# A change to a kernel

A Trainium2 kernel in raw Bass. Each change is traced through the code before it is run; then its result is given, and at the end why.

## The inputs

From the reference program:

~~~python
kernel_name = 'mk_flamingo_gated_d4_seqx_r8_9e8736'
~~~

The reference program's inputs, by name, type and shape:

~~~text
x: float32 [16, 64, 128]
ctx_1024: float32 [16, 64, 128]
itok_BxS_8_8191: int32 [16, 64]
itok_BxS2_1_8191: int32 [16, 64]
mask_BxSxS2_if1: int32 [16, 64, 64]
mask_BxS2_bk0: bool [16, 64]
g_xattn: float32 [4]
g_ffn: float32 [4]
L0_xattn_W: float32 [128, 256]
L0_xattn_b: float32 [128]
L0_ffn_Wq: float32 [128, 256]
L0_ffn_bq: float32 [256]
L0_ffn_bn_gamma: float32 [32]
L0_ffn_bn_beta: float32 [32]
L0_ffn_sub_key0: float32 [32, 16]
L0_ffn_sub_key1: float32 [32, 16]
L0_ffn_expert_down: float32 [128, 128]
L0_ffn_expert_up: float32 [128, 128]
L1_xattn_W_q: float32 [128, 128]
L1_xattn_W_k: float32 [128, 128]
L1_xattn_W_v: float32 [128, 128]
L1_xattn_W_o: float32 [128, 128]
L1_ffn_rW1: float32 [64, 128]
L1_ffn_rb1: float32 [64]
L1_ffn_ln_g: float32 [64]
L1_ffn_ln_b: float32 [64]
L1_ffn_rW2: float32 [8, 64]
L1_ffn_rb2: float32 [8]
L1_ffn_qW: float32 [8, 128, 128]
L1_ffn_qb: float32 [8, 128]
L1_ffn_kW: float32 [8, 128, 128]
L1_ffn_kb: float32 [8, 128]
L1_ffn_vW: float32 [8, 128, 128]
L1_ffn_vb: float32 [8, 128]
L1_ffn_oW: float32 [8, 128, 128]
L1_ffn_ob: float32 [8, 128]
L2_xattn_Wq: float32 [128, 128]
L2_xattn_Wk: float32 [128, 128]
L2_xattn_Wv: float32 [128, 128]
L2_xattn_Wo: float32 [128, 128]
L2_ffn_gate_w: float32 [16, 128]
L2_ffn_w1: float32 [16, 64, 128]
L2_ffn_w3: float32 [16, 64, 128]
L2_ffn_w2: float32 [16, 128, 64]
L2_ffn_sw1: float32 [64, 128]
L2_ffn_sw3: float32 [64, 128]
L2_ffn_sw2: float32 [128, 64]
L3_xattn_ln_x_g: float32 [128]
L3_xattn_ln_x_b: float32 [128]
L3_xattn_ln_l_g: float32 [128]
L3_xattn_ln_l_b: float32 [128]
L3_xattn_q_gamma: float32 [64]
L3_xattn_k_gamma: float32 [64]
L3_xattn_W_q: float32 [128, 128]
L3_xattn_W_kv: float32 [128, 256]
L3_xattn_W_out: float32 [128, 128]
L3_xattn_b_out: float32 [128]
L3_ffn_fast_b: float32 [16, 16]
L3_ffn_w_fc: float32 [512, 128]
L3_ffn_w_proj: float32 [128, 512]
L3_ffn_u: float32 [512, 16]
L3_ffn_v: float32 [16, 128]
L3_ffn_gate: float32 []
~~~

## The kernel

This version passes the check below. Parts that the changes do not touch are left out, as marked.

~~~python
from contextlib import ExitStack
import numpy as np
import concourse.bass as bass
from concourse import mybir
F32 = mybir.dt.float32
I32 = mybir.dt.int32
BF16 = mybir.dt.bfloat16
ACT = mybir.ActivationFunctionType
ALU = mybir.AluOpType
AX = mybir.AxisListType
P = 128
BATCH, SEQ, DIM = 16, 64, 128
TOKENS = BATCH * SEQ
# ... lines 14 to 31 left out
RING_Q, RING_V = 8, 5
PAIRS_H = HEADS // 2
# ... lines 34 to 57 left out
def build(nc, d_x, d_ctx, d_ctxt, d_pack, d_gates, d_qpos, d_kpos, d_mask, d_keep, d_out):
    ctx = ExitStack()
    with ctx:
        def sb(name, cols, dt=F32):
            return ctx.enter_context(nc.sbuf_tensor(name, [P, cols], dt))
        def sem(name):
            return ctx.enter_context(nc.semaphore(name))
        bank = [ctx.enter_context(nc.psum_tensor(f"bank{i}", [P, HALF], F32)) for i in range(8)]
        pack = sb("pack", PACK_COLS)
        def W(name, a=0, n=None, rows=P):
            at, width = OFFSET[name]
            return pack[0:rows, at + a:at + a + (width if n is None else n)]
# ... lines 70 to 72 left out
        CT = sb("ctxT", TOKENS)
# ... lines 74 to 76 left out
        QT = sb("QT", RING_Q * P)
# ... lines 78 to 85 left out
        rstd = sb("rstd", TILES)
# ... lines 87 to 107 left out
        MV = mv[:, :].rearrange("p (t c) -> p t c", c=2)
# ... lines 109 to 122 left out
        std_ready = sem("std_ready")
# ... lines 124 to 144 left out
        def half_rstd_pool(g, n, j):
            half = slice(4 * j, 4 * j + 4)
            g.wait_ge(var_ready, 2 * n + j + 1)
            g.tensor_scalar(shifted[:, half], MV[:, half, 1], EPS, None, ALU.add).then_inc(own_pool, 1)
            g.wait_ge(own_pool, 2 * n + j + 2)
            g.tensor_tensor(rstd[:, half], shifted[:, half], minus_half[:, 0:4], ALU.pow).then_inc(std_ready, 1)
        def norm_pool(g, n):
            for j in range(2):
                half_rstd_pool(g, n, j)
            g.wait_ge(std_ready, 2 * n + 2)
# ... lines 155 to 169 left out
        def add_to_x(v, k, half, src):
            xs = X[:, HALF * half:HALF * half + HALF]
            return v.scalar_tensor_tensor(xs, src, gate[:, k:k + 1], xs, ALU.mult, ALU.add)
        CS = small[:, 0:BATCH]
        CSB = SCR[:, 0:TOKENS]
        def half_moments_vector(v, o, j):
# ... lines 176 to 178 left out
            for t in range(4 * j, 4 * j + 4):
                ins = v.bn_aggr(MV[:, t, :], STATS[:, t, :])
            ins.then_inc(var_ready, 1)
        def half_scaled_vector(v, n, j):
            v.wait_ge(std_ready, 2 * n + j + 1)
            for t in range(4 * j, 4 * j + 4):
                v.tensor_scalar(h_tile(t), x_tile(t), MV[:, t, 0:1], rstd[:, t:t + 1], ALU.subtract, ALU.mult)\
# ... lines 186 to 201 left out
        def context_mean_vector(v, o):
            v.wait_ge(in_ctx, 16)
            o.link(v.tensor_reduce(CS, CT[:, :].rearrange("p (b s) -> p b s", b=BATCH), AX.X, ALU.add))
# ... lines 205 to 280 left out
            pe.wait_ge(b_kept, 2)
            pe.matmul(bank[5][0:RANK, :], W("b_fb", rows=RANK), W("b_ut", rows=RANK), start=True, stop=True)\
                .then_inc(b_sum, 1)
            pe.matmul(bank[6][:, :], W("ones"), wabs, start=True, stop=True).then_inc(b_sum, 1)
            for c in range(CHUNKS):
                ins = pe.matmul(bank[7][:, 0:P], W("ones"), pabs[:, P * c:P * c + P], start=(c == 0), stop=(c == 3))
            ins.then_inc(b_sum, 1)
        def weights_fast_tensor(pe):
            pe.wait_ge(b_kept, 5)
            pe.matmul(bank[7][:, :], W("b_v", rows=RANK), t1, start=True, stop=True).then_inc(b_sum, 1)
        def weights_sums_scalar(a):
            a.wait_ge(b_sum, 1)
            a.copy(t1, bank[5][0:RANK, :]).then_inc(b_kept, 1)
            a.wait_ge(b_sum, 2)
            a.wait_ge(pk_keys, 3)
            a.copy(wsum, bank[6][:, :]).then_inc(b_kept, 1)
            a.wait_ge(b_sum, 3)
            a.copy(psum, bank[7][:, 0:P]).then_inc(b_kept, 1)
        def weights_fast_scalar(a):
# ... lines 300 to 306 stand in the diff
            v.wait_ge(in_small, 16 * 3)
            o.link(v.tensor_copy(qposf[:, :], qpos[:, :]))
            o.link(v.tensor_scalar(MADD[:, :], mask, 0.0, MASKED, ALU.is_equal, ALU.mult))
            for t in range(TILES):
                here = slice(SEQ * t, SEQ * t + SEQ)
                v.scalar_tensor_tensor(ND[:, here], kpos[:, here], qposf[:, t:t + 1], MADD[:, here],
                                       ALU.subtract, ALU.add)
        def l0f_keys_vector(v, o):
            v.wait_ge(pk_keysum, 1)
            v.tensor_scalar(knorm, bank[2][:, 0:2 * PK_KEYS], 1e-24, None, ALU.max).then_inc(pk_keys, 1)
        def l0f_spread_keys_vector(v, o):
            v.wait_ge(pk_keyr, 1)
            o.link(v.reciprocal(knorm, knorm))
            shape = [P, 4, 2 * PK_KEYS]
            v.tensor_tensor(keybd.rearrange("p (h k) -> p h k", h=4), W("pk_keys").rearrange("p (h k) -> p h k", h=4),
                            knorm[:, None, :].to_broadcast(shape), ALU.mult).then_inc(pk_keys, 1)
        def l0f_vector(v, o):
            for j in range(2):
# ... lines 325 to 374 left out
            for step in range(TILES + 4):
# ... lines 376 to 415 left out
                    v.tensor_tensor(p0nt[:, t], near0, near[:, :, None].to_broadcast([P, PK_HEADS, PK_FAR]),
                                    ALU.mult).then_inc(pk_p0, 1)
                    o.settle()
                    v.tensor_reduce(far[:, t, PK_KEYS - 1:PK_KEYS], rem, AX.X, ALU.add).then_inc(pk_far, 1)
                    v.wait_ge(pk_p0, t + 1)
                    v.wait_ge(pk_far, t + 1)
                t = step - 3
                if 0 <= t < TILES:
                    v.wait_ge(pk_pwread, t + 1)
                    if t == 0:
                        v.wait_ge(pk_gelu, 2)
                    if t >= 2:
                        v.wait_ge(pk_out, t - 1)
                    v.tensor_tensor(wg[:, t % 2], bank[t % 2][:, 0:P], gelu_t[:, P * t:P * t + P], ALU.mult)\
                        .then_inc(pk_wg, 1)
                t = step - 4
                if 0 <= t < TILES:
                    peer_to_x(v, t)
# ... lines 434 to 440 stand in the diff
                elif step == TILES + 3:
                    next_stats_vector(v, o, 1, (7,))
        def next_stats_vector(v, o, j, tiles):
            for t in tiles:
                v.wait_ge(pk_x, t + 1)
                o.mark(v.bn_stats(STATS[:, t, :], x_tile(t)))
            if tiles[-1] == 4 * j + 3:
                o.settle()
# ... lines 449 to 459 stand in the diff
                a.activation(h_tile(t), x_tile(t), ACT.Identity, bias=nshift[:, t:t + 1], scale=rstd[:, t:t + 1])\
                    .then_inc(normed, 1)
        def next_turn_tensor(pe, j):
            for t in range(4 * j, 4 * j + 4):
                pe.wait_ge(normed, 2 * TILES + t + 1)
                ins = pe.transpose(bank[4][:, P * (t % 4):P * (t % 4) + P], h_tile(t), ident)
            ins.then_inc(turned, 1)
        def next_turn_scalar(a, j):
            a.wait_ge(turned, 4 + j + 1)
            a.copy(HT[:, HALF * j:HALF * j + HALF], bank[4][:, :]).then_inc(ht_ready, 1)
        def keys_ahead_tensor(pe):
            pe.wait_ge(in_pack[2], REST)
            pe.wait_ge(pk_mask, TILES)
            pe.wait_ge(pk_chosen, TILES)
            for i in range(AHEAD):
                pe.matmul(bank[5 + i][:, 0:P], W("a1_k"), CT[:, P * i:P * i + P], start=True, stop=True)\
                    .then_inc(a_keys, 1)
        def keys_ahead_scalar(a):
            for i in range(AHEAD):
                a.wait_ge(a_keys, i + 1)
                a.copy(KT[:, P * i:P * i + P], bank[5 + i][:, 0:P]).then_inc(a_k, 1)
# ... lines 481 to 492 left out
        def l0f_tensor(pe):
# ... lines 494 to 548 left out
            weights_fast_tensor(pe)
            pe.wait_ge(pk_gelu, 2)
            pe.wait_ge(pk_rn, 2)
            for t in range(TILES):
                if t + 3 < TILES:
                    scores(t + 3)
                if t >= 2:
                    pe.wait_ge(pk_wg, t - 1)
                out = bank[t % 2][:, 0:P]
                if t == TILES - 2:
                    keys_ahead_tensor(pe)
                pe.wait_ge(pk_pw, t + 1)
                for h in range(PK_HEADS):
                    if h == PK_HEADS - 1:
                        pe.wait_ge(pk_far, t + 1)
                        pe.matmul(out[P - PK_KEYS:P, :], far[:, t, :], ident, start=False, stop=False)
                    ins = pe.matmul(out, pw[:, t % 2, h].rearrange("p i k -> p (i k)"), ident,
                                    start=(h == 0), stop=(h == PK_HEADS - 1))
# ... lines 567 to 572 stand in the diff
            a.wait_ge(pk_keys, 2)
            a.activation(knorm, knorm, ACT.Sqrt).then_inc(pk_keyr, 1)
            a.wait_ge(in_pack[1], 16)
            for j in range(2):
                for a_ in range(2):
                    a.wait_ge(pk_moments, 2 * j + a_ + 1)
                    a.activation(qa[:, a_, HALF * j:HALF * j + HALF], bank[4 + 2 * a_ + j][:, :], ACT.Identity,
                                 bias=W("pk_bq", a_, 1)).then_inc(pk_qa, 1)
            a.wait_ge(pk_qvar, 1)
            a.activation(pkst[:, 35:36], pkst[:, 34:35], ACT.Sqrt).then_inc(pk_qrstd, 1)
            for i in range(3):
                j, a_ = divmod(i, 2)
                a.wait_ge(pk_qn, i + 1)
                a.activation(sq[:, a_, HALF * j:HALF * j + HALF], qn[:, a_, HALF * j:HALF * j + HALF], ACT.Square)\
                    .then_inc(pk_sq, 1)
            weights_sums_scalar(a)
            position_bias_scalar(a, range(2))
            a.wait_ge(pk_n2t, 1)
            for j in range(2):
                src = bank[2][:, :].rearrange("p (c j a g) -> p j c a g", c=4, j=2, a=2)[:, j, :, :, 0:8]
                a.activation(rn[:, 64 * j:64 * j + 64].rearrange("p (c a g) -> p c a g", c=4, a=2), src, ACT.Sqrt)\
# ... lines 594 to 633 left out
        a_proj, a_q, a_v = sem("a_proj"), sem("a_q"), sem("a_v")
        a_kbd, a_s, a_max, a_sub, a_exp = sem("a_kbd"), sem("a_s"), sem("a_max"), sem("a_sub"), sem("a_exp")
        a_t, a_pv, a_inv, a_ots, a_out, a_x = (sem("a_t"), sem("a_pv"), sem("a_inv"), sem("a_ots"), sem("a_out"),
                                               sem("a_x"))
        a_pt = [sem("a_pt0"), sem("a_pt1")]
        rope_q, rope_k = sem("rope_q"), sem("rope_k")
        lead_s, lead_t, lead_pv, lead_out = 2, 3, 4, 5
        class Attention:
            def __init__(self, first, gate_k, wq, wk, wv, wo, rope=False, biased=False, keys=None,
                         queries=None):
                self.first, self.n, self.gate_k = first, TILES, gate_k
                self.wq, self.wk, self.wv, self.wo = wq, wk, wv, wo
                self.rope, self.biased, self.keys, self.queries = rope, biased, keys, queries
        spread_keys = SCR[:, 0:8192].rearrange("p (u b h k) -> p u b h k", u=TILES, b=2, h=PAIRS_H)
        cross2_queries = SCR[:, 4096:5120]
        cross1 = Attention(0, 2, "a1_q", "a1_k", "a1_v", "a1_o", biased=True, keys=spread_keys, queries=QT)
        cross2 = Attention(TILES, 4, None, None, "a2_v", "a2_o", rope=True, keys=KBDu,
                           queries=cross2_queries)
# ... lines 652 to 660 stand in the diff
                    g = A.first + i
                    if A.rope:
                        pe.wait_ge(rope_q, i // 4 + 1)
                        if i == 0:
                            pe.wait_ge(m_sub, 2 * BATCH)
                    else:
                        pe.wait_ge(a_q, g + 1)
                    pe.wait_ge(a_kbd, g + 1)
                    q0 = P * (g % RING_Q)
                    if g > 0:
                        pe.wait_ge(a_sub, 2 * g - 1)
                    if g > 0:
                        pe.wait_ge(a_sub, 2 * g)
                    for b in range(2):
                        for half in range(2):
                            rows = slice(SEQ * half, SEQ * half + SEQ)
                            ins = pe.matmul(bank[S_BANK[half]][SEQ * b:SEQ * b + SEQ, :],
                                            A.queries[rows, q0 + SEQ * b:q0 + SEQ * b + SEQ],
# ... lines 679 to 693 left out
                if A.rope and s == 4:
                    late_rope_tensor(pe, 3, "a2_q")
                i = s - lead_pv
                if 0 <= i < A.n:
                    g = A.first + i
                    pe.wait_ge(a_v, g + 1)
                    if A.biased and i == 0:
# ... lines 701 to 711 left out
                    if A.biased:
                        pe.matmul(bank[O_BANK][:, P:2 * P], W("ones", rows=1), W("ones", rows=1),
                                  start=True, stop=False)
                    for j in (0, 2, 4, 6, 1, 3, 5, 7):
                        at = 1024 * (g % 2) + P * j
                        ins = pe.matmul(bank[O_BANK][V_COLS * (j // 2):V_COLS * (j // 2 + 1), P:2 * P],
                                        W("sum_cols", V_COLS * (j % 2), V_COLS), PTB[:, at:at + P],
                                        start=(j % 2 == 0 and not A.biased), stop=(j % 2 == 1))
                    ins.then_inc(a_pv, 1)
                if A.biased and s == 3:
                    next_turn_tensor(pe, 1)
                i = s
                if i < A.n:
                    g, t = A.first + i, i
                    if g > 1:
                        pe.wait_ge(a_v, g - 1)
                    if A.rope:
                        pe.wait_ge(rp_b, 3)
# ... lines 730 to 740 stand in the diff
                    ins.then_inc(a_proj, 1)
                if A.biased and s == 2:
                    pe.wait_ge(pk_x, TILES)
                    out_bias_tensor(pe)
                i = s - lead_out
                if 0 <= i < A.n:
                    g = A.first + i
                    pe.wait_ge(a_ots, g + 1)
                    if g > 0:
                        pe.wait_ge(a_x, g)
                    elif A.biased:
                        pe.wait_ge(r_ob, 2)
                    if A.rope and i == 0:
                        pe.wait_ge(rp_b, 5)
                    pe.matmul(bank[Y_BANK][:, 0:P], OTB[:, P * (g % 2):P * (g % 2) + P], W(A.wo),
                              start=True, stop=True).then_inc(a_out, 1)
                if A.rope and s == 3:
                    half_turn(pe, 1, 7)
                if A.rope and s == 4:
                    late_rope_tensor(pe, 4, "a2_qp")
                if A.rope and s == 10:
                    pe.wait_ge(a_v, 2 * TILES)
                    four_turn(pe, F_NORM, h_half(0), 5)
# ... lines 764 to 774 stand in the diff
                if 0 <= i < A.n:
                    g = A.first + i
                    a.wait_ge(a_proj, g + 1)
                    pj, q0 = bank[PJ_BANK[g % 2]], P * (g % RING_Q)
                    if not A.rope:
                        if i >= AHEAD:
                            a.copy(KT[:, q0:q0 + P], pj[:, 0:P]).then_inc(a_k, 1)
                        a.mul(QT[:, q0:q0 + P], pj[:, P:2 * P], SCALE8).then_inc(a_q, 1)
                    if g >= RING_V:
                        a.wait_ge(a_pv, g - RING_V + 1)
                    for half in range(2):
                        rows = slice(SEQ * half, SEQ * half + SEQ)
                        src = pj[rows, 2 * P:4 * P].rearrange("p (m j c d) -> p m j c d", m=PAIRS_H, j=2, c=2)
                        dst = VMu[rows, g % RING_V].rearrange("p b j c -> p (b j c)")\
                            .rearrange("p (m x c d) -> p m x c d", m=PAIRS_H, x=4, c=2)
                        ins = a.copy(dst[:, :, 0:4:3, half, :], src[:, :, :, half, :])
                    ins.then_inc(a_v, 1)
                i = s - lead_t
                if 0 <= i < A.n:
# ... lines 794 to 797 left out
                            a.wait_ge(a_pv, g - 1)
                        at = 1024 * (g % 2) + HALF * half
                        a.copy(PTB[:, at:at + HALF], bank[PT_BANK[half]][:, :]).then_inc(a_pt[half], 1)
                i = s - lead_s
                if 0 <= i < A.n:
                    g = A.first + i
                    for half in range(2):
                        a.wait_ge(a_sub, 2 * g + half + 1)
                        at = 1024 * (g % 2) + HALF * half
                        a.activation(PB[:, at:at + HALF], PB[:, at:at + HALF], ACT.Exp).then_inc(a_exp, 1)
                if A.biased and s == 2:
                    out_bias_scalar(a)
                    next_normalise_scalar(a, 1)
                elif A.biased and s == 3:
                    next_turn_scalar(a, 1)
                if A.rope and s == 3:
                    half_turned(a, 1, 7)
                if A.rope and s == 10:
# ... lines 816 to 824 stand in the diff
                if 0 <= i < A.n:
                    g, t = A.first + i, i
                    v.wait_ge(a_out, g + 1)
                    v.scalar_tensor_tensor(Xt[:, t, :], bank[Y_BANK][:, 0:P], gate[:, A.gate_k:A.gate_k + 1],
                                           Xt[:, t, :], ALU.mult, ALU.add).then_inc(a_x, 1)
                i = s - lead_s
                if 0 <= i < A.n:
                    g = A.first + i
                    parts = []
                    for half in range(2):
                        at = 1024 * (g % 2) + HALF * half
                        parts.append((PB[:, at:at + HALF].rearrange("p (h k) -> p h k", h=8),
                                      bank[S_BANK[half]][:, :].rearrange("p (h k) -> p h k", h=8),
                                      rowmax[:, 8 * half:8 * half + 8]))
                    for half, (probs, scores, m) in enumerate(parts):
                        v.wait_ge(a_s, 2 * g + half + 1)
                        if A.biased:
                            o.link(v.tensor_tensor(scores, scores, bias1[:, i, 8 * half:8 * half + 8, :], ALU.add))
                        v.tensor_reduce(m, scores, AX.X, ALU.max).then_inc(a_max, 1)
                        if g >= 2 and half == 0:
                            v.wait_ge(a_t, 2 * (g - 1))
# ... lines 846 to 853 stand in the diff
                    late_rope_vector(v, 3)
                if A.biased and s < FIRST_BATCH:
                    router_vector(v, o, s, MIDDLE)
# ... lines 857 to 862 stand in the diff
                    g = A.first + i
                    v.wait_ge(a_pv, g + 1)
                    v.reciprocal(inverse[:, :], bank[O_BANK][:, P:2 * P]).then_inc(a_inv, 1)
                    v.wait_ge(a_inv, g + 1)
                    if g >= 2:
                        v.wait_ge(a_out, g - 1)
                    v.tensor_tensor(OTB[:, P * (g % 2):P * (g % 2) + P], bank[O_BANK][:, 0:P], inverse[:, :], ALU.mult)\
                        .then_inc(a_ots, 1)
                if A.rope and s == 4:
                    late_rope_vector(v, 4)
                if A.rope and s == 9:
                    v.wait_ge(a_x, TILES + FOUR)
                    four_stats(v, o, F_NORM, x_half(0))
                elif A.rope and s == 10:
# ... lines 877 to 883 stand in the diff
                g = A.first + i
                if A.rope:
                    if i == 1:
                        rope_pool(gp, 2, KT, 1, rope_k, 3)
                        half_power(gp, 1)
                    elif i == 2:
                        gp.wait_ge(normed, 4 * TILES)
                    elif i == 4:
                        rope_pool(gp, 3, cross2_queries, 1, rope_q, 5)
                        gp.wait_ge(m_pt, 2 * BATCH)
                    gp.wait_ge(rope_k, i // 4 + 1)
                else:
                    if i == 0:
# ... lines 897 to 902 stand in the diff
                keys = KT[:, P * (g % RING_Q):P * (g % RING_Q) + P].rearrange("p (b k) -> p b k", b=2)
                shape = [P, 2, PAIRS_H, SEQ]
                gp.tensor_tensor(A.keys[:, i], keys[:, :, None, :].to_broadcast(shape),
                                 W("head_rows")[:, None, :, None].to_broadcast(shape), ALU.mult)\
                    .then_inc(a_kbd, 1)
                if A.biased and i == A.n - 2:
                    router_pool(gp, 7)
        def l1x_vector(v, o):
            attend_vector(v, o, cross1)
        def l1x_pool(g):
            attend_pool(g, cross1)
            for s in range(8, FIRST_BATCH - 1):
                router_pool(g, s)
        bias_heads = bias1.rearrange("p t h k -> p h t k")
        def position_bias_scalar(a, heads):
            for h in heads:
                a.mul(bias_heads[:, h], ND.rearrange("p (t k) -> p t k", t=TILES),
                            float(np.float32((2.0 ** (-8.0 / HEADS)) ** (h + 1))))
        r_var, r_std, r_norm, r_turn = sem("r_var"), sem("r_std"), sem("r_norm"), sem("r_turn")
# ... lines 922 to 930 stand in the diff
        END = {7: ((0, 0),), 9: ((0, 2), (1, 0)), 11: ((0, 4), (1, 2)), 13: ((1, 4), (2, 0)), 15: ((2, 2),),
               17: ((2, 4),)}
        router_tiles = ((0, 1), (2, 3), (4, 5, 6, 7))
        router_prior = {(2, 1): (1, 5), (2, 2): (2, 1), (1, 6): (2, 2), (2, 3): (1, 6), (2, 4): (2, 3), (2, 6): (2, 7)}
        router_order = [e for s in range(FIRST_BATCH + BATCH) for place in (EARLY, LATE, MIDDLE, END)
                        for e in place.get(s, ()) if not (place is MIDDLE and e[1] in (1, 3)) and
                        not (place is END and e[1] in (2, 4))]
        def nth(c, stage, *kinds):
            return sum(st in (kinds or (stage,)) for _, st in router_order[0:router_order.index((c, stage)) + 1])
        def stage_bank(c, stage):
            return 5 + c if c == 0 or (c == 1 and stage <= 4) else 7
        def wait_evacuated(pe, c, stage):
            if stage in (1, 3):
                pe.wait_ge(r_ht, nth(c, stage, 1, 3))
            elif stage in (2, 4):
                pe.wait_ge(r_hc, nth(c, stage, 2, 4))
            elif stage in (5, 7):
                pe.wait_ge(m_maskc, nth(c, stage, 5, 7))
            else:
                pe.wait_ge(r_ready, nth(c, stage, 6, 8))
        def router_tensor(pe, s, place):
            for c, stage in place.get(s, ()):
# ... lines 953 to 1008 left out
        def router_scalar(a, s, place):
            for c, stage in place.get(s, ()):
                src, tiles = bank[stage_bank(c, stage)], router_tiles[c]
                n = len(tiles)
                if stage == 1:
                    a.wait_ge(r_turn, nth(c, 1, 1, 3))
                    a.copy(ht(tiles[0], n), src[:, 0:n * P]).then_inc(r_ht, 1)
                elif stage == 2:
                    a.wait_ge(r_h, nth(c, 2, 2, 4))
                    a.copy(r1[c], src[:, 0:n * AE_HID]).then_inc(r_hc, 1)
                elif stage == 3:
                    a.wait_ge(r_turn, nth(c, 3, 1, 3))
                    a.activation(r1t[c], src[0:AE_HID, 0:n * P], ACT.Relu, bias=W("r_b", rows=AE_HID),
                                 scale=W("r_g", rows=AE_HID)).then_inc(r_ht, 1)
                elif stage == 4:
                    a.wait_ge(r_h, nth(c, 4, 2, 4))
                    a.copy(choice(c, "lt"), src[:, 0:n * AE]).then_inc(r_hc, 1)
                elif stage in (5, 7):
# ... lines 1027 to 1031 left out
                    a.copy(pick_t[:, :, at:at + 2 * P], src[:, :].rearrange("p (s t) -> p s t", s=2)).then_inc(m_maskc, 1)
                else:
                    a.wait_ge(r_gt, nth(c, stage, 6, 8))
                    if stage == 6:
                        a.copy(pair_gates[:, 0:BATCH].rearrange("p (b t) -> p b t", b=2)[:, :, tiles[0]:tiles[0] + n],
                               src[:, 0:2 * n].rearrange("p (b t) -> p b t", b=2))
                    at = P * tiles[stage - 6]
                    a.copy(GT[0:AE, at:at + 2 * P], src[0:AE, P:3 * P]).then_inc(r_ready, 1)
        def router_vector(v, o, s, place):
            for c, stage in place.get(s, ()):
# ... lines 1042 to 1065 left out
        def router_normalise_vector(v, c, stage):
            v.wait_ge(r_std, nth(c, stage - 1, 0, 2))
            for j, t in enumerate(router_tiles[c]):
                dst = h_tile(t) if stage == 1 else router_rows(c, stage, j)
                ins = v.tensor_scalar(dst, router_rows(c, stage, j), MV[:, t, 0:1], rstd[:, t:t + 1],
                                      ALU.subtract, ALU.mult)
            ins.then_inc(r_norm, 1)
        def router_stats_vector(v, o, c, stage):
# ... lines 1074 to 1081 left out
            for t in tiles:
                ins = v.bn_aggr(MV[:, t, :], STATS[:, t, :])
            ins.then_inc(r_var, 1)
        def router_pool(g, s):
            for c, stage in END.get(s, ()):
                if stage in (0, 2):
# ... lines 1088 to 1091 left out
                    g.tensor_scalar(shifted[:, here], MV[:, here, 1], EPS, None, ALU.add).then_inc(r_eps, 1)
                    g.wait_ge(r_eps, k)
                    g.tensor_tensor(rstd[:, here], shifted[:, here], minus_half[:, 0:len(tiles)], ALU.pow)\
# ... lines 1095 to 1107 left out
        pick_t = PB[:, :].rearrange("p (s t) -> p s t", s=2)
        ohx = tuple(SCR[:, a:a + 2 * P * n].rearrange("p (s t c) -> p s t c", s=2, t=n)
                    for a, n in ((5120, 2), (5632, 2), (6144, 4)))
        pair_p = (KT[:, 0:HALF], KT[:, HALF:2 * HALF], P2[:, :], KBD[:, 4096:4096 + HALF])
        pair_pt = (PTB[:, 0:HALF], PTB[:, HALF:2 * HALF])
        pair_o = (PTB[:, 2 * HALF:3 * HALF], PTB[:, 3 * HALF:4 * HALF])
        mt_all = QT[:, :].rearrange("p (h k) -> p h k", h=PAIRS_H)
        r1 = tuple(KBD[:, a:a + AE_HID * n] for a, n in ((5120, 2), (5248, 2), (5376, 4)))
        r1t = tuple(KBD[0:AE_HID, a:a + P * n] for a, n in ((5632, 2), (5888, 2), (6144, 4)))
        pair_w = (KBD[:, 6656:6664], KBD[:, 6664:6672])
        def by_expert(x):
            return x.rearrange("p (t e) -> p t e", e=AE)
        wide_choice = ("lt", "eq", "pri", "oh0", "oh1", "go0", "go1")
        thin_choice = ("top0", "top1", "first", "gap", "g_first", "g_second")
        def choice(c, name):
            n = len(router_tiles[c])
            if name in wide_choice:
                at, width = P * c + AE * n * wide_choice.index(name), AE * n
# ... lines 1126 to 1132 stand in the diff
            for i, four in enumerate(("K0 K1 K2 K3", "Q0 K4 Q1 K5", "Q2 K6 Q3 Q4", "Q5 K7 Q6 Q7")):
                pieces += [(q, x[0], int(x[1])) for x in four.split()] + [(q, "V", i)]
        QUARTER_PIECES = 2 * PAIRS_H + 4
        def q_count(n):
            return sum(kind == "Q" for _, kind, _ in pieces[0:n])
        def ev_count(n):
            return sum(kind != "q" for _, kind, _ in pieces[0:n])
        def pieces_of(b):
            first = QUARTER_PIECES + 5 * b
            return tuple(range(first, first + 5)) if first < len(pieces) else ()
        def piece_bank(n):
            return n % 2 + (0 if n < 2 * PAIRS_H else 5)
        def piece_tensor(pe, n):
            q, kind, i = pieces[n]
            if n < 2:
                pe.wait_ge(a_sub, 2 * TILES)
            elif pieces[n - 2][1] == "q":
                pe.wait_ge(m_qd, pieces[n - 2][2] // 2 + 1)
            else:
                pe.wait_ge(m_ev, ev_count(n - 1))
            if n == 2 * PAIRS_H:
                wait_evacuated(pe, 0, 6)
                wait_evacuated(pe, 1, 4)
            if n % QUARTER_PIECES == 0:
                pe.wait_ge(r_ht, nth(min(q, 2), 1, 1, 3))
            out = bank[piece_bank(n)]
            if kind == "V":
                at = SEQ * (4 * q + i)
                for rh in range(2):
                    ins = pe.matmul(out[SEQ * rh:SEQ * rh + SEQ, :], HT[:, at:at + SEQ], W("e_v", HALF * rh, HALF),
                                    start=True, stop=True)
            else:
                ins = pe.matmul(out[:, 0:2 * P], W("e_k" if kind == "K" else "e_q", P * i, P),
                                HT[:, 2 * P * q:2 * P * q + 2 * P], start=True, stop=True)
            ins.then_inc(m_pj, 1)
        def piece_scalar(a, n):
            q, kind, i = pieces[n]
            if kind == "q":
                return
            a.wait_ge(m_pj, n + 1)
            src = bank[piece_bank(n)]
            if kind == "K":
                if q >= 2:
                    a.wait_ge(m_s, 8 * (q - 1))
                ins = a.activation(kq[:, q % 2, i, :], src[:, 0:2 * P], ACT.Identity, bias=W("e_kb", i, 1))
            elif kind == "V":
                if q >= 2:
                    a.wait_ge(m_pv, 4 * (q - 1))
                ins = a.copy(vq[:, q % 2, i, :], src[:, :])
            else:
                k = q_count(n)
                if k >= 2:
                    a.wait_ge(m_q, k - 1)
                ins = a.activation(qs[k % 2], src[:, 0:2 * P], ACT.Identity, bias=W("e_qb", i, 1))
            ins.then_inc(m_ev, 1)
# ... lines 1188 to 1303 left out
        def l1f_tensor(pe):
            for b in range(BATCH + 2):
                todo = pieces_of(b)
                if b < BATCH:
# ... lines 1308 to 1328 left out
                    if b == 0:
                        for n in range(2 * PAIRS_H, QUARTER_PIECES):
                            piece_tensor(pe, n)
                    for n in todo[0:1]:
                        piece_tensor(pe, n)
                    router_tensor(pe, FIRST_BATCH + b, EARLY)
# ... lines 1335 to 1340 left out
                for k in range(2):
# ... lines 1342 to 1349 left out
                    for n in todo[1:3] if k == 0 else todo[3:4]:
                        piece_tensor(pe, n)
                router_tensor(pe, FIRST_BATCH + b, LATE)
# ... lines 1353 to 1373 left out
                for n in todo[4:5]:
                    piece_tensor(pe, n)
# ... lines 1376 to 1388 left out
        def l1f_scalar(a):
            for b in range(BATCH + 1):
                todo = pieces_of(b)
                if b == 0:
                    for u in range(2):
                        for n in range(2 * PAIRS_H + 2 * u, 2 * PAIRS_H + 2 * u + 2):
                            piece_scalar(a, n)
                        a.wait_ge(m_sub, u + 1)
                        a.activation(pair_p[u], pair_p[u], ACT.Exp, scale=SCALE8).then_inc(m_exp, 1)
                for n in todo[0:1]:
                    piece_scalar(a, n)
                router_scalar(a, FIRST_BATCH + b, EARLY)
                if b == 13:
                    half_turned(a, 0, 5)
                for k in range(2):
# ... lines 1404 to 1413 left out
                    for n in todo[1:3] if k == 0 else todo[3:4]:
                        piece_scalar(a, n)
                router_scalar(a, FIRST_BATCH + b, LATE)
                for n in todo[4:5]:
                    piece_scalar(a, n)
# ... lines 1419 to 1452 left out
        def half_stats(v, o, j):
# ... lines 1454 to 1457 left out
            for t in four:
                ins = v.bn_aggr(MV[:, t, :], STATS[:, t, :])
            ins.then_inc(var_ready, 1)
        def half_power(g, j):
            half = slice(4 * j, 4 * j + 4)
            g.wait_ge(var_ready, 7 + j)
            g.tensor_scalar(shifted[:, half], MV[:, half, 1], EPS, None, ALU.add).then_inc(own_pool, 1)
            g.wait_ge(own_pool, 8 + j)
            g.tensor_tensor(rstd[:, half], shifted[:, half], minus_half[:, 0:4], ALU.pow).then_inc(std_ready, 1)
        def half_normalise(v, j):
            v.wait_ge(std_ready, 7 + j)
            for t in range(4 * j, 4 * j + 4):
                v.tensor_scalar(h_tile(t), x_tile(t), MV[:, t, 0:1], rstd[:, t:t + 1], ALU.subtract, ALU.mult)\
# ... lines 1471 to 1479 left out
        def rope_tensor(pe, n, src, j):
# ... lines 1481 to 1484 left out
            rhs = (CT if src == "k" else HT)[:, HALF * j:HALF * j + HALF]
            pe.matmul(bank[5][:, :], W(f"a2_{src}"), rhs, start=True, stop=True)
            pe.matmul(bank[6][:, :], W(f"a2_{src}p"), rhs, start=True, stop=True).then_inc(rp, 1)
# ... lines 1488 to 1493 left out
        def rope_product(v, out, at, src, k):
            return v.tensor_tensor(out[:, at:at + HALF].rearrange("p (b s) -> p b s", b=8),
                                   bank[k][:, :].rearrange("p (b s) -> p b s", b=8),
                                   W(src)[:, None, :].to_broadcast([P, 8, SEQ]), ALU.mult)
        def rope_vector(v, o, n, src):
# ... lines 1499 to 1502 left out
            o.mark(rope_product(v, t_cos, at, f"cos{src}", 5))
            o.settle()
            rope_product(v, t_sin, at, f"sin{src}", 6).then_inc(rp_b, 1)
# ... lines 1506 to 1538 left out
        gated = (CT[:, 0:HALF], CT[:, HALF:2 * HALF])
# ... lines 1540 to 1582 left out
        def four_stats(v, o, c, src):
            for i in range(FOUR):
                o.mark(v.bn_stats(STATS[:, FOUR * (c % 2) + i, :], src(i)))
            o.settle()
            for i in range(FOUR):
                ins = v.bn_aggr(MV[:, FOUR * (c % 2) + i, :], STATS[:, FOUR * (c % 2) + i, :])
            ins.then_inc(var_ready, 1)
        def four_power(g, c, twice=False):
            here = slice(FOUR * (c % 2), FOUR * (c % 2) + FOUR)
            g.wait_ge(var_ready, 9 + c)
            if twice:
                g.tensor_scalar(shifted[:, here], MV[:, here, 1], 1.0 + EPS, EPS * EPS, ALU.mult, ALU.add)\
                    .then_inc(own_pool, 1)
            else:
                g.tensor_scalar(shifted[:, here], MV[:, here, 1], EPS, None, ALU.add).then_inc(own_pool, 1)
            g.wait_ge(own_pool, 10 + c)
            g.tensor_tensor(rstd[:, here], shifted[:, here], minus_half[:, 0:4], ALU.pow).then_inc(std_ready, 1)
        def four_normalise(v, c, src, dst):
            v.wait_ge(std_ready, 9 + c)
            for i in range(FOUR):
                j = FOUR * (c % 2) + i
                v.tensor_scalar(dst(i), src(i), MV[:, j, 0:1], rstd[:, j:j + 1], ALU.subtract, ALU.mult)\
                    .then_inc(normed, 1)
        def four_turn(pe, c, src, k):
            for i in range(FOUR):
                pe.wait_ge(normed, 4 * TILES + FOUR * c + i + 1)
                ins = pe.transpose(bank[k][:, P * i:P * i + P], src(i), ident)
# ... lines 1610 to 1782 left out
        def latent_project_tensor(pe, h, pairs):
            A, B, C = FREE_BANKS[h]
# ... lines 1785 to 1799 left out
        def latent_turn_tensor(pe, h):
            A, B, C = FREE_BANKS[h]
            for i, k in enumerate((B, C, A)):
# ... lines 1803 to 1806 left out
                src = half_cols(qq, h) if i == 0 else half_cols(kk, 2 * h + i - 1)
                for j in range(4):
                    ins = pe.transpose(bank[k][:, P * j:P * j + P], src[:, P * j:P * j + P], ident)
# ... lines 1810 to 1825 left out
        def latent_probs_tensor(pe, h):
            A, B, C = FREE_BANKS[h]
# ... lines 1828 to 1833 left out
        def latent_values_tensor(pe, h):
            A, B, C = FREE_BANKS[h]
# ... lines 1836 to 1873 left out
        def latent_project_scalar(a, h, pairs):
            A, B, C = FREE_BANKS[h]
# ... lines 1876 to 1878 left out
            for i in pairs:
                r = 4 * h + i
                a.wait_ge(l_q, 5 * h + i + 2)
                src = bank[A if i % 2 else C][:, :].rearrange("p (b c) -> p b c", b=2)
                a.copy(vv[:, 2 * r:2 * r + 2, :, 0:L_DIM],
                       src[:, :, P:2 * P].rearrange("p b (h d) -> p b h d", h=L_HEADS))
                a.copy(kk[:, 2 * P * r:2 * P * r + 2 * P].rearrange("p (b c) -> p b c", b=2), src[:, :, 0:P])\
# ... lines 1886 to 1889 left out
        def latent_turn_scalar(a, h):
            A, B, C = FREE_BANKS[h]
# ... lines 1892 to 1904 left out
        def latent_probs_scalar(a, h):
            A, B, C = FREE_BANKS[h]
# ... lines 1907 to 2143 left out
        def tail_pool(g):
            for c in range(TILES):
                if c == 4:
                    g.wait_ge(std_ready, TILES + c)
# ... lines 2148 to 2152 left out
        cross1.ht_need = 4
        block = ctx.enter_context(nc.Block())
        @block.sync
        def _(sp):
# ... lines 2157 to 2161 left out
            sp.dma_start(CT[:, :], d_ctxt).then_inc(in_ctx, 16)
# ... lines 2163 to 2171 left out
                if k == 0:
                    sp.wait_ge(a_kbd, 2 * TILES)
                    sp.dma_start(keep, d_keep).then_inc(in_ctx, 16)
                    sp.dma_start(Ct, d_ctx.rearrange("(t p) d -> p t d", p=P)).then_inc(in_ctx, 16)
                    for j in range(2):
                        sp.wait_ge(final_x, j + 1)
                        sp.dma_start(d_out.rearrange("(t p) d -> p t d", p=P)[:, 4 * j:4 * j + 4],
                                     Xt[:, 4 * j:4 * j + 4]).then_inc(out_stored, 16)
                end_layer(sp, k)
            sp.wait_ge(out_stored, 32)
        @block.gpsimd
        def _(g):
            for k in LAYERS:
                if k == 0:
                    g.memset(minus_half[:, :], -0.5).then_inc(own_pool, 1)
                    g.memset(VM[:, :], 0.0)
                    g.memset(far.rearrange("p t k -> p (t k)"), 0.0)
                    norm_pool(g, 0)
# ... lines 2190 to 2195 stand in the diff
                    attend_pool(g, cross2)
                    tail_pool(g)
                end_layer(g, k)
        @block.scalar
        def _(a):
            for k in LAYERS:
                if k == 0:
                    a.wait_ge(in_gates, 16)
                    a.activation(gate[:, :], gates_in[:, :], ACT.Tanh).then_inc(gate_ready, 1)
                    turn_scalar(a, 0)
                    turn_scalar(a, 1)
                    weights_abs_scalar(a)
                    l0f_scalar(a)
                    a.wait_ge(in_pack[2], REST)
                    keys_ahead_scalar(a)
                    next_normalise_scalar(a, 0)
                    next_turn_scalar(a, 0)
                    attend_scalar(a, cross1)
                    l1f_scalar(a)
# ... lines 2215 to 2218 left out
        def _(pe):
            for k in LAYERS:
                if k == 0:
                    l0x_tensor(pe)
                    l0f_tensor(pe)
                    attend_tensor(pe, cross1)
# ... lines 2225 to 2375 left out
~~~

## The check

Each version is built for the chip and then run in the instruction-level simulator with its race detector on. The run must end, and the outputs must be finite and agree with the reference within bounds. A version can fail by a data race, a semaphore race, a deadlock, NaN or inf, wrong values, a read of memory that it has not written, or a refusal by the build. The simulator fills memory that was never written with NaN and refuses most reads of bytes that still belong to an earlier tile.

## Change 1, to the kernel above

~~~diff
--- before.py
+++ after.py
@@ -300,7 +300,7 @@
             a.wait_ge(b_sum, 4)
             a.copy(fast, bank[7][:, :]).then_inc(b_kept, 1)
         nshift = rsum[:, 0:TILES]
-        c1_shift, a_keys = sem("c1_shift"), sem("a_keys")
+        c1_minus, c1_shift, a_keys = sem("c1_minus"), sem("c1_shift"), sem("a_keys")
         a_k = sem("a_k")
         AHEAD = 2
         def l0f_ahead_vector(v, o):
@@ -434,7 +434,6 @@
                 if step == TILES:
                     next_stats_vector(v, o, 0, range(4))
                 elif step == TILES + 1:
-                    next_shift_vector(v, 0)
                     next_stats_vector(v, o, 1, (4, 5))
                 elif step == TILES + 2:
                     next_stats_vector(v, o, 1, (6,))
@@ -449,11 +448,12 @@
                 for t in range(4 * j, 4 * j + 4):
                     ins = v.bn_aggr(MV[:, t, :], STATS[:, t, :])
                 ins.then_inc(var_ready, 1)
-        def next_shift_vector(v, j):
+        def next_shift_pool(g, j):
             half = slice(4 * j, 4 * j + 4)
-            v.wait_ge(std_ready, 4 + j + 1)
-            v.scalar_tensor_tensor(nshift[:, half], MV[:, half, 0], -1.0, rstd[:, half], ALU.mult, ALU.mult)\
-                .then_inc(c1_shift, 1)
+            g.tensor_scalar(nshift[:, half], MV[:, half, 0], -1.0, None, ALU.mult).then_inc(c1_minus, 1)
+            g.wait_ge(c1_minus, j + 1)
+            g.wait_ge(std_ready, 4 + j + 1)
+            g.tensor_tensor(nshift[:, half], nshift[:, half], rstd[:, half], ALU.mult).then_inc(c1_shift, 1)
         def next_normalise_scalar(a, j):
             a.wait_ge(c1_shift, j + 1)
             for t in range(4 * j, 4 * j + 4):
@@ -567,6 +567,8 @@
                 ins.then_inc(pk_pwread, 1)
                 if t >= 1:
                     up(t - 1)
+            pe.wait_ge(a_k, 1)
+            values_tensor(pe, cross1, 0)
             next_turn_tensor(pe, 0)
             up(TILES - 1)
         def l0f_scalar(a):
@@ -652,9 +654,17 @@
         bias1 = KBD[:, :].rearrange("p (t h k) -> p t h k", t=TILES, h=HEADS)
         S_BANK, PT_BANK, O_BANK, PJ_BANK, Y_BANK = (0, 1), (2, 3), 4, (5, 6), 7
         inverse = sb("inverse", P)
+        def values_tensor(pe, A, i):
+            pj = bank[PJ_BANK[i % 2]]
+            for b in range(2):
+                src = CT[:, P * i + SEQ * b:P * i + SEQ * b + SEQ]
+                for half in range(2):
+                    ins = pe.matmul(pj[SEQ * half:SEQ * half + SEQ, P * (2 + b):P * (3 + b)], src,
+                                    W(A.wv), start=True, stop=True)
+            return ins
         def attend_tensor(pe, A):
             for s in range(A.n + lead_out + 1):
-                if A.biased and s >= 11:
+                if A.biased and s >= 12:
                     router_tensor(pe, s, EARLY)
                 i = s - lead_s
                 if 0 <= i < A.n:
@@ -730,11 +740,8 @@
                     pj = bank[PJ_BANK[g % 2]]
                     if not A.rope and i >= AHEAD:
                         pe.matmul(pj[:, 0:P], W(A.wk), CT[:, P * t:P * t + P], start=True, stop=True)
-                    for b in range(2):
-                        src = CT[:, P * t + SEQ * b:P * t + SEQ * b + SEQ]
-                        for half in range(2):
-                            ins = pe.matmul(pj[SEQ * half:SEQ * half + SEQ, P * (2 + b):P * (3 + b)], src,
-                                            W(A.wv), start=True, stop=True)
+                    if A.rope or i > 0:
+                        ins = values_tensor(pe, A, i)
                     if not A.rope:
                         pe.wait_ge(ht_ready, A.ht_need + i // 4 + 1)
                         ins = pe.matmul(pj[:, P:2 * P], W(A.wq), ht(t), start=True, stop=True)
@@ -764,11 +771,15 @@
                 elif A.rope and s == 11:
                     logits_tensor(pe, 0)
                 if A.biased:
-                    if s < 11:
+                    if s < 12:
                         router_tensor(pe, s, EARLY)
+                    if s == 10:
+                        for n in first_pieces[s]:
+                            piece_tensor(pe, n)
                     router_tensor(pe, s, LATE)
-                    for n in first_pieces.get(s, ()):
-                        piece_tensor(pe, n)
+                    if s > 10:
+                        for n in first_pieces.get(s, ()):
+                            piece_tensor(pe, n)
         def attend_scalar(a, A):
             for s in range(FIRST_BATCH if A.biased else A.n + lead_t + 1):
                 i = s - 1
@@ -816,9 +827,13 @@
                     turned_scalar(a, F_NORM, 0, 5)
                 if A.biased:
                     router_scalar(a, s, EARLY)
+                    if s == 10:
+                        for n in first_pieces[s]:
+                            piece_scalar(a, n)
                     router_scalar(a, s, LATE)
-                    for n in first_pieces.get(s, ()):
-                        piece_scalar(a, n)
+                    if s > 10:
+                        for n in first_pieces.get(s, ()):
+                            piece_scalar(a, n)
         def attend_vector(v, o, A):
             for s in range(lead_s, A.n + lead_out + 2):
                 i = s - lead_out - 1
@@ -846,8 +861,6 @@
                         v.wait_ge(a_max, 2 * g + half + 1)
                         v.tensor_tensor(probs, scores, m[:, :, None].to_broadcast([P, 8, SEQ]),
                                         ALU.subtract).then_inc(a_sub, 1)
-                if A.biased and s == 2:
-                    next_shift_vector(v, 1)
                 if A.rope and s == 2:
                     half_normalise(v, 1)
                 if A.rope and s == 4:
@@ -857,6 +870,7 @@
                     if s >= 11:
                         for n in first_pieces.get(s, ()):
                             piece_vector(v, n)
+                    if s >= 12:
                         router_vector(v, o, s, END)
                 i = s - lead_pv
                 if 0 <= i < A.n:
@@ -877,7 +891,7 @@
                     four_normalise(v, F_NORM, x_half(0), h_half(0))
                 elif A.rope and s == 12:
                     choose_four_vector(v, o, 0)
-                if A.biased and s < 11:
+                if A.biased and s < 12:
                     router_vector(v, o, s, END)
         def attend_pool(gp, A):
             for i in range(A.n):
@@ -897,6 +911,7 @@
                         gp.wait_ge(pk_score, TILES)
                     elif i == 2:
                         half_rstd_pool(gp, 2, 1)
+                        next_shift_pool(gp, 1)
                     elif i == 6:
                         gp.wait_ge(pk_out, TILES)
                     gp.wait_ge(a_k, g + 1)
@@ -922,9 +937,9 @@
         r_ht, r_h, r_hc, r_sub, r_exp = sem("r_ht"), sem("r_h"), sem("r_hc"), sem("r_sub"), sem("r_exp")
         r_gates, r_gt, r_ready, r_ob = sem("r_gates"), sem("r_gt"), sem("r_ready"), sem("r_ob")
         FIRST_BATCH = 14
-        EARLY = {9: ((0, 2),), 11: ((0, 4), (1, 2)), 13: ((1, 4),), 15: ((2, 2),), 16: ((1, 6),), 17: ((2, 4),),
+        EARLY = {9: ((0, 2),), 11: ((1, 1), (0, 4), (1, 2)), 13: ((1, 4),), 15: ((2, 2),), 16: ((1, 6),), 17: ((2, 4),),
                  20: ((2, 7),), 21: ((2, 6),), 22: ((2, 8),)}
-        LATE = {8: ((0, 1),), 10: ((0, 3), (1, 1)), 12: ((0, 5), (1, 3)), 13: ((0, 6),), 14: ((1, 5), (2, 1)),
+        LATE = {8: ((0, 1),), 10: ((0, 3),), 11: ((0, 5),), 12: ((1, 3),), 13: ((0, 6),), 14: ((1, 5), (2, 1)),
                 16: ((2, 3),), 18: ((2, 5),)}
         MIDDLE = {8: ((0, 1),), 10: ((0, 3), (1, 1)), 12: ((1, 3),), 13: ((0, 9),), 14: ((2, 1),), 15: ((1, 9),),
                   16: ((2, 3),), 19: ((2, 9),)}
@@ -1126,7 +1141,7 @@
             else:
                 at, width = P * c + AE * n * len(wide_choice) + n * thin_choice.index(name), n
             return small[:, at:at + width]
-        first_pieces = {11: range(0, 6), 12: range(6, 10), 13: range(10, 16)}
+        first_pieces = {10: range(0, 4), 11: range(4, 8), 12: range(8, 12), 13: range(12, 16)}
         pieces = [(0, "K", i) for i in range(PAIRS_H)]
         pieces += [(0, "q" if i % 2 else "Q", i) for i in range(PAIRS_H)] + [(0, "V", i) for i in range(4)]
         for q in range(1, QUARTERS):
@@ -2190,6 +2205,7 @@
                     norm_pool(g, 1)
                     l0f_pool(g)
                     half_rstd_pool(g, 2, 0)
+                    next_shift_pool(g, 0)
                     g.wait_ge(in_pack[2], REST)
                     l1x_pool(g)
                     expert_pool(g)
~~~

### Trace

1. The hunks, in order.
 - Semaphore `c1_minus` is added beside `c1_shift`.
 - The vector call `next_shift_vector(v, 0)` at step TILES+1 goes.
 - `next_shift_pool` replaces the vector helper. It touches `nshift` (= `rsum[:, 0:TILES]`), `MV`, `rstd`, `c1_minus`, `std_ready`, `c1_shift`.
 - `l0f_tensor` gains `wait_ge(a_k, 1)` and `values_tensor(pe, cross1, 0)`: bank 5, columns 256:512.
 - `values_tensor` is defined. The tensor threshold for EARLY moves from 11 to 12.
 - In the projection, cross1 i=0 skips the values.
 - At s=10 the pieces stand before LATE, on tensor and scalar.
 - On vector the second shift call goes, and END moves late at s=11.
 - Pool calls the shift at i=2 and after `half_rstd_pool(g, 2, 0)`.
 - EARLY/LATE: (1,1) goes to EARLY 11, (0,5) to LATE 11. `first_pieces` becomes four groups of four.

2. Shift on Pool, j=0. `half_rstd_pool(g, 2, 0)` waits `var_ready` 5, so `MV[:, 0:4]` is written. It then increments `std_ready` to 5. The multiply by -1 increments `c1_minus` to 1, and Pool waits for 1 before reading `nshift` back. `std_ready >= 4+0+1` = 5 covers `rstd`. For j=1 the values are `var_ready` 6, `c1_minus` 2, `std_ready` 6. All operands are in SBUF, so Pool may use them. The arithmetic equals the old -mean*rstd.

3. Is `c1_shift` still counted correctly? It has one increment per half, both from Pool, and both vector calls are gone. The scalar engine waits j+1. Half 0 is issued before `l1x_pool`, half 1 inside i=2. At i=2 the shift stands before `gp.wait_ge(a_k, g + 1)` (3). Scalar produces `a_k` 3 at s=3, after its `next_normalise_scalar(a, 1)` at s=2. No cycle arises.

4. Does the earlier Pool write to `rsum` meet another user? The old write stood in vector order at the end of step 9. The new one can run as soon as `var_ready` reaches 5, at step 8. Other uses of `rsum` stand in left-out lines, so the printed lines show no clash; this stays a residue. Does a later `MV` write overtake Pool's read? Router stats come at s=7 and later. Scalar has by then waited `c1_shift` and fed `normed`, the turned HT and the projections, which order them.

5. Early values. Keys for i=0 lie in bank 5 columns 0:128, and scalar copies them with `then_inc(a_k, 1)`. The wait for 1 therefore keeps tensor out of bank 5 during that read. Scalar's second copy reads bank 6, a different bank. `W("a1_v")` and CT: `in_pack[2]` was waited in `keys_ahead_tensor`; CT was already read there. Each matmul is a start/stop group, so cleared bits cost nothing.

6. Can the wait hang? `keys_ahead_scalar` follows `l0f_scalar`. The very next tensor item, `next_turn_tensor(pe, 0)`, waits `normed` from `next_normalise_scalar(a, 0)`, which is issued after `keys_ahead_scalar`. The new wait thus asks for less than the next one, and `up(TILES - 1)` stood behind it already.

7. In `attend_tensor` at i=0, cross1 takes neither the key nor the values branch. `ins` is the Q matmul, which carries `a_proj` 1. The Trainium skill's TensorE page says matmuls start and complete in program order, so `a_proj` 1 covers the values. For i=1, `values_tensor` uses bank 6. Tensor has passed `normed` after both key copies. For cross2, g=8+i and i%2 = g%2, so the banks agree; `A.rope` takes the branch and `ins` is set.

8. Router order from the tables: s7 (0,0); s8 (0,1); s9 (0,2),(1,0); s10 (0,3); s11 (1,1),(0,4),(1,2),(0,5); s12 (1,3); s13 (1,4),(0,6),(0,9),(2,0).
 - Kinds 1,3: (0,1),(0,3),(1,1),(1,3). Vector MIDDLE gives 8:(0,1), 10:(0,3),(1,1), 12:(1,3). These match.
 - Kinds 2,4: (0,2),(0,4),(1,2),(1,4), alike on tensor, scalar and vector END.
 - Kinds 0,2: (0,0),(0,2),(1,0),(1,2),(2,0), as END issues them.

 Counts match increments.

9. Tensor at s=10: pieces 0..3. n=0 and 1 wait `a_sub` 16, which vector issues at s=9 (i=7), and n=0 also `r_ht` 1. n=2 waits `m_ev` 1, from scalar's pieces at s=10, which stand before its LATE (0,3). Scalar's earlier work at s=10 needs `a_t` from tensor i=7, issued earlier in that trip. Tensor then does (0,3), scalar likewise. Banks 0 and 1 are free, since `a_sub` 16 means the scores were read. The `kq` address is in a left-out line; `m_pj` follows `a_sub` 16, so the score operands are past use.

10. s=11. Tensor does pv i=7, out i=6, then (1,1), (0,4), (1,2), then (0,5), then pieces 4..7. (1,1) in bank 6 needs vector's MIDDLE 10. (0,5) needs vector's (0,4), now at the end of trip 11. Before it vector needs `a_out` 6 (tensor s=10) and `a_pv` 8 (tensor s=11, before the router), then `r_hc` from scalar EARLY. Scalar EARLY follows tensor EARLY in the same order. The chain is acyclic. Had END stayed early it would also run; moving it only puts pv first.

11. Does scalar's (0,5) copy into `pick_t`, which is PB, hit live probabilities? PB is last read by the transposes of i=7 at s=10, and scalar waited for them to fill PTB. Free. `ohx` starts at SCR 5120; `spread_keys` was last read at s=9.

12. s=12: vector first takes `a_out` 7 (tensor s=11), then MIDDLE (1,3), which needs Pool's power for (1,2), then pieces 8..11. Tensor s=12 does out i=7 with `a_ots` 8 (vector s=11) and `a_x` 7, LATE (1,3), then pieces 8..11. Piece 8 waits `m_ev` 7, scalar s=11. The q pieces 9 and 11 are evacuated by vector in that trip. Vector skips group 10, which holds only K, and `piece_scalar` returns only for kind q, so K is scalar's. s=13: pieces 12..15 end at 16 = `2 * PAIRS_H`, where `l1f_tensor` continues. None lost or doubled.

13. No fault is found in the printed lines. The riskiest new access is Pool's write of `nshift` over `rsum`, whose other users are unprinted; `g.wait_ge(var_ready, 2 * n + j + 1)` in `half_rstd_pool` orders it behind vector up to step 8. Next comes tensor's write to bank 5, closed by `pe.wait_ge(a_k, 1)`. The forecast is a pass, with a data race as the leftover risk.

Verdict before the run: it passes the check (chance of passing: 77 in 100).

### Result

The version passed the check. It also gave the right result on a Trainium2 chip.

## Why change 1 passed

A near version failed with a data race:

~~~text
PsumBankConflict: PSUM bank conflict (core 0): PE WRITE(bank5) and the earlier Activation READ(bank5) both use PSUM bank 5, partitions 0-31, and nothing orders them: the earlier instruction is Activation instruction #113 and engine PE is only synchronized with Activation instructions through #110.
Prior Instruction I-672 : ACT TensorCopy wait:S[a_keys]>=1 out=[dt.float32@KT_set:[[1024, 128], [1, 128]]] in=[dt.float32@bank5_set:[[512, 128], [1, 128]]]  update:S[a_k]++1
[cut]
~~~

From that version to this one:

~~~diff
--- before.py
+++ after.py
@@ -568,4 +568,5 @@
                 if t >= 1:
                     up(t - 1)
+            pe.wait_ge(a_k, 1)
             values_tensor(pe, cross1, 0)
             next_turn_tensor(pe, 0)
~~~

The place that could most easily have broken is bank 5. `keys_ahead_tensor` puts the first keys in `bank[5][:, 0:P]`, and `keys_ahead_scalar` reads them out with `.then_inc(a_k, 1)`. The change then makes `l0f_tensor` write the first values into the same bank, columns 256 to 511, by `values_tensor(pe, cross1, 0)`. The columns are disjoint, but the Trainium skill's PSUM page states the rule by bank and 32-partition quadrant: TensorE and ScalarE may not use one at once, whichever bytes they touch.

`pe.wait_ge(a_k, 1)` keeps it right, because the copy's own completion raises `a_k`. The near version lacks only that line. Its message names a PE write and the ACT copy waiting `S[a_keys]>=1` and updating `S[a_k]++1`, both on bank 5, partitions 0-31, with PE synchronized only through Activation #110 against #113. The later wait on `normed` in `next_turn_tensor(pe, 0)` also follows the copy, but it stands after the write. One is enough: the second copy reads bank 6, which tensor first rewrites in `attend_tensor`, after those `normed` waits.

The trace in hindsight. The forecast was right. Step 5 decided it: it tied the wait for 1 to the scalar copy of bank 5 and put the second copy in bank 6; step 6 showed that the wait cannot hang. Step 4 rested on left-out lines for other users of `rsum`, and step 13 ranked that as the riskiest access, above the bank the near version's run shows to be the exposed one. The pass, in the simulator and on the chip, shows no clash over `rsum` for this version. Step 10's remark that END could have stayed early at s=11 is not run.

To carry over. When a matmul is moved ahead of the waits that used to precede it, list every other engine's last access to that PSUM bank, disjoint columns included, and find a completion wait placed before the moved write, not merely near it.
